# A change to a kernel

A Trainium2 kernel in Tile for eight cores. Each change is traced through the code before it is run; then its result is given, and at the end why.

## The inputs

From the reference program:

~~~python
kernel_name = 'mk_early_fusion_d1_tok_img1024_r4_38bcdd'
~~~

The reference program's inputs, by name, type and shape, before any split over the cores:

~~~text
x: bfloat16 [64, 3, 84, 84]
txt: bfloat16 [64, 77, 256]
L0_tok_W: bfloat16 [768, 256]
L0_attn_Wq: bfloat16 [256, 256]
L0_attn_Wk: bfloat16 [256, 256]
L0_attn_Wv: bfloat16 [256, 256]
L0_attn_gq: bfloat16 [16]
L0_attn_gk: bfloat16 [16]
L0_attn_Wo: bfloat16 [256, 256]
L0_attn_bo: bfloat16 [256]
L0_attn_ln_w: bfloat16 [256]
L0_attn_ln_b: bfloat16 [256]
L0_ffn_Wg: bfloat16 [256, 8]
L0_ffn_W1: bfloat16 [8, 256, 1024]
L0_ffn_b1: bfloat16 [8, 1024]
L0_ffn_W2: bfloat16 [8, 1024, 256]
L0_ffn_b2: bfloat16 [8, 256]
~~~

## The kernel

This version passes the check below. Lines that stand in the diff are not repeated here, as marked.

~~~python
import concourse.bass as bass
import concourse.tile as tile
from concourse import mybir
BF = mybir.dt.bfloat16
F16 = mybir.dt.float16
F32 = mybir.dt.float32
I32 = mybir.dt.int32
U32 = mybir.dt.uint32
ALU = mybir.AluOpType
ACT = mybir.ActivationFunctionType
AX = mybir.AxisListType
NB, T, NI, NT, D = 8, 102, 25, 77, 256
E, F, CAP = 8, 1024, 3264
GROUPS = [(0, 3), (3, 6), (6, 8)]
EPS = 1e-5
THRESH, SHARP = 0.29514, 15.0
SL = 128
Q = 4
def input_shard_spec():
    m = ("core_a", "core_b", "hbm")
    return {"x": (m, None, None, None), "txt": (m, None, None)}
def kernel(tc, ins, outs):
    nc = tc.nc
    V, S, G, PE, SP = nc.vector, nc.scalar, nc.gpsimd, nc.tensor, nc.sync
    x, txt, out = ins["x"], ins["txt"], outs[0]
    PSUM = bass.MemoryType.PSUM
    from contextlib import ExitStack
    es = ExitStack()
# ... lines 29 to 53 stand in the diff
                              reason="accumulation groups share a bank")
        def behind(later, earlier, why):
            tc.add_manual_dep(later.ins, earlier.ins.name,
# ... lines 57 to 87 stand in the diff
        b2 = cp.tile([E, D], BF, name="b2")
        W1 = cp.tile([128, E, 2, F], BF, name="W1")
        W2 = cp.tile([128, E, 8, D], BF, name="W2")
        b1r = cp.tile([4, E, 2, 128], BF, name="b1r")
        ident = cp.tile([128, 128], BF, name="ident")
        ones = cp.tile([128, 128], BF, name="ones")
        upper = cp.tile([128, 128], BF, name="upper")
        hsel = cp.tile([128, 8], BF, name="hsel")
        G.memset(ones[:], 1.0)
        G.affine_select(out=ident[:], in_=ones[:], pattern=[[-1, 128]], compare_op=ALU.is_equal, fill=0.0,
                        base=0, channel_multiplier=1)
        htmp = cp.tile([128, 8], BF, name="htmp")
        G.affine_select(out=htmp[:], in_=ones[:, :8], pattern=[[-16, 8]], compare_op=ALU.is_ge, fill=0.0,
# ... lines 101 to 107 stand in the diff
        lnb = cp.tile([128, 2], BF, name="lnb")
        V.tensor_copy(lnb[:], vps[:, 2:4])
        wqk = cp.tile([128, 2, 2, D], BF, name="wqk")
# ... lines 111 to 117 stand in the diff
                    mi = PE.matmul(bps[:, 2 * i + m:2 * i + m + 1], lhsT=wraw[n][:, k, 128 * m:128 * m + 128],
                                   rhs=lnb[:, k:k + 1], start=k == 0, stop=k == 1)
                    if i + m > 0 and k == 0:
                        after(mi, last)
# ... lines 122 to 139 stand in the diff
            for m in range(2):
                V.tensor_scalar(gsel[:, i, m, 16 * i + 8 * m:16 * i + 8 * m + 8], hsel[:], vT[:, 4 + i:5 + i], None, op0=ALU.mult)
        cb = cp.tile([128, 1], F32, name="cb")
        G.memset(cb[:], -0.5 * SHARP * THRESH)
        G.affine_select(out=upper[:], in_=ones[:], pattern=[[1, 128]], compare_op=ALU.is_gt, fill=0.0,
                        base=0, channel_multiplier=-1)
        iof = cp.tile([128, 128], F32, name="iof")
        G.iota(iof[:], pattern=[[1, 128]], base=0, channel_multiplier=0, allow_small_or_imprecise_dtypes=True)
        ioe = cp.tile([128, E], F32, name="ioe")
        G.iota(ioe[:], pattern=[[SL, E]], base=0, channel_multiplier=0, allow_small_or_imprecise_dtypes=True)
        io16 = cp.tile([128, 128], F16, name="io16")
        G.tensor_copy(io16[:], iof[:])
        onf = pre_p.tile([128, T], F32, name="onf")
        G.memset(onf[:], 1.0)
        shf = pre_p.tile([128, T], F32, name="shf")
        G.affine_select(out=shf[:], in_=onf[:], pattern=[[-1, T]], compare_op=ALU.is_equal, fill=0.0,
                        base=NI, channel_multiplier=1)
        shi = pre_p.tile([128, 4, NI], F32, name="shi")
        G.affine_select(out=shi[:], in_=onf[:, :NI].unsqueeze(1).broadcast_to([128, 4, NI]), pattern=[[-32, 4], [-1, NI]],
                        compare_op=ALU.is_equal, fill=0.0, base=0, channel_multiplier=1)
        trif = cp.tile([128, 8, 8], F32, name="trif")
        G.affine_select(out=trif[:], in_=onf[:, :64].rearrange("p (a b) -> p a b", a=8), pattern=[[1, 8], [-1, 8]],
                        compare_op=ALU.is_gt, fill=0.0, base=0, channel_multiplier=0)
        bsel = cp.tile([4, 4, SL], BF, name="bsel")
        G.affine_select(out=bsel[:], in_=ones[:4, :].unsqueeze(1).broadcast_to([4, 4, SL]), pattern=[[-1, 4], [0, SL]],
                        compare_op=ALU.is_equal, fill=0.0, base=0, channel_multiplier=1)
        RW = 3 * T + 128
        ress = [cp.tile([128, RW], F16, name=f"res{j}") for j in range(8)]
        for t_ in ress:
            G.memset(t_[:, 4 * T:], 0.0)
        xp = pre_p.tile([128, 3, 400], BF, name="xp")
        scr = nc.dram_tensor("patch_scr", [600, 256], BF)
        for c in range(3):
            o = xp[:, c, :].rearrange("p (pw pi pj) -> p pw pi pj", pi=5, pj=5)
            i = xs[:, c, :].rearrange("p (pi pj pw) -> p pw pi pj", pj=5, pw=16)
            if c < 2:
                V.tensor_copy(o, i)
            else:
# ... lines 178 to 183 stand in the diff
                SP.dma_start(out=bo[:], in_=ins["L0_attn_bo"][:].unsqueeze(0).broadcast_to([128, D])),
                SP.dma_start(out=wg[:], in_=ins["L0_ffn_Wg"][:, :].rearrange("(k p) e -> p k e", p=128)),
                SP.dma_start(out=b2[:], in_=ins["L0_ffn_b2"][:, :]),
                SP.dma_start(out=b1r[:], in_=ins["L0_ffn_b1"][:, :].rearrange("e (a f p) -> f e a p", a=2, p=128))]
        for w_ in rest:
            behind(w_, xst, "loads needed later queue behind the patches")
        for e in range(E):
# ... lines 191 to 197 stand in the diff
            r = slice(0, rows)
            V.tensor_scalar(ti[r], xv.bitcast(I32), 1, None, op0=ALU.logical_shift_right)
            V.tensor_scalar(y[r].bitcast(I32), ti[r], -1, 0x5F3759DF, op0=ALU.mult, op1=ALU.add)
            for _ in range(2):
                V.tensor_tensor(t[r], y[r], y[r], op=ALU.mult)
                V.scalar_tensor_tensor(t[r], t[r], -0.5, xv, op0=ALU.mult, op1=ALU.mult)
                V.scalar_tensor_tensor(y[r], t[r], 1.5, y[r], op0=ALU.add, op1=ALU.mult)
            return y
        def lnln(mv, rows, nb, tag):
            ab = wk.tile([128, 2, nb], F32, name="ab", tag=tag + "ab")
            r = slice(0, rows)
            V.tensor_scalar(ab[r, 0, :], mv[r, :, 1], EPS, None, op0=ALU.add)
            V.tensor_scalar(ab[r, 1, :], mv[r, :, 1], 1.0 + EPS, EPS * EPS, op0=ALU.mult, op1=ALU.add)
            y = rsqrt(ab[r].rearrange("p a b -> p (a b)"), rows, 2 * nb, tag)
            sc = wk.tile([128, nb], F32, name="sc", tag=tag + "sc")
            V.scalar_tensor_tensor(sc[r], ab[r, 1, :], 0.5, y[r, 0:nb], op0=ALU.mult, op1=ALU.mult)
            V.tensor_tensor(sc[r], sc[r], y[r, nb:2 * nb], op=ALU.mult)
            return y, sc
        x1T = cp.tile([128, 2, NB, T], BF, name="x1T")
        qp = cp.tile([128, 2, 2, NB, T], BF, name="qp")
        kk = cp.tile([128, 2, NB, T], BF, name="kk")
# ... lines 219 to 236 stand in the diff
        for b in range(NB):
# ... lines 238 to 271 stand in the diff
                                rawt[q][:, c, :].rearrange("p (b t) -> p b t", b=Q), op=ALU.mult)
# ... lines 273 to 292 stand in the diff
                for hf in range(2):
                    for bb in range(Q):
                        PE.matmul(ep_[32 * bb:32 * bb + 32, :D], lhsT=unT[:, hf, Q * q + bb, j:96:3], rhs=tw[:, 2 * j + hf, :],
                                  start=n == 0, stop=n == 5)
                    n += 1
            V.bn_stats(sti[:, q, :], ep_[:, :D])
            V.bn_aggr(mvi[:, q, :], sti[:, q, :])
        ri, sci = lnln(mvi, 128, 2, "li")
# ... lines 301 to 307 stand in the diff
                (V.tensor_copy if m == 0 else S.copy)(
                    x1T[:, m, Q * q:Q * q + Q, 0:NI], tp[:, 128 * m:128 * m + 128].rearrange("p (b t) -> p b t", b=Q)[:, :, :NI])
# ... lines 310 to 334 stand in the diff
                             start=False, stop=bb == Q - 1, skip_group_check=True)
        sc2 = cp.tile([128, NB, 2], F32, name="sc2")
        G.memset(sc2[:, :, 0], 1.0)
        V.tensor_copy(sc2[:T, :, 1], sps[:T, :NB])
        for q in range(2):
            for bb in range(Q):
                (V.tensor_copy if bb % 2 == 0 else S.copy)(H[0:NI, Q * q + bb, :], emb[q][32 * bb:32 * bb + NI, :D])
        for b in range(NB):
            G.tensor_tensor(H[:T, b, :], H[:T, b, :], bo[:T, :], op=ALU.add)
        early.close()
        late = es.enter_context(tc.tile_pool(name="late", bufs=2))
        evp = es.enter_context(tc.tile_pool(name="evp", bufs=3))
        GR = [{"gi": gi, "b0": b0, "nb": b1 - b0} for gi, (b0, b1) in enumerate(GROUPS)]
        state = {"acc": None}
        cnt = cp.tile([128, 16], F32, name="cnt")
        mv2 = cp.tile([128, NB, 2], F32, name="mv2")
# ... lines 351 to 357 stand in the diff
            for v in range(6):
                i, m = (0, v // 2) if v < 4 else (1, v - 4)
                mi = PE.matmul(vp[:T, 256:288], lhsT=qp[:, m, v % 2, b, :] if i == 0 else kk[:, m, b, :], rhs=gsel[:, i, m, :],
                               start=v == 0, stop=v == 5)
                if v == 0:
                    after(mi, last)
            V.tensor_tensor(gt[:T], vp[:T, 256:288].rearrange("p (a h) -> p a h", a=2),
# ... lines 365 to 374 stand in the diff
                res = ress[4 * (b % 2) + j]
                S.activation(res[:T, :4 * T], sp[:T, :4 * T], ACT.Tanh, bias=cb[:T, 0:1], scale=0.5 * SHARP)
                for s4 in range(4):
                    h = 8 * (s4 // 2) + 2 * j + s4 % 2
                    mi = PE.matmul(av[:, 16 * h:16 * h + 16], lhsT=res[:T, T * s4:T * s4 + 128], rhs=gv[:T, 16 * h:16 * h + 16],
                                   start=False, stop=(j == 3 and s4 == 3), skip_group_check=True)
# ... lines 381 to 391 stand in the diff
            st2 = wk.tile([128, 6], F32, name="st2", tag="st2")
            V.bn_stats(st2[:T, :], H[:T, b, :])
            V.bn_aggr(mv2[:T, b, :], st2[:T, :])
        def stage3(gd):
            gi, b0, nb = gd["gi"], gd["b0"], gd["nb"]
            acc = state["acc"]
            a2 = wk.tile([128, nb], F32, name="a2", tag="a2")
            V.tensor_scalar(a2[:T], mv2[:T, b0:b0 + nb, 1], EPS, None, op0=ALU.add)
# ... lines 400 to 414 stand in the diff
                        after(mi, last)
                    last = mi
            lg = wk.tile([128, nb, 8], F32, name="lg", tag="lg")
            V.tensor_copy(lg[:T].rearrange("p b e -> p (b e)"), lgp[:T, :8 * nb])
            mx = wk.tile([128, nb, 8], F32, name="mx", tag="mx")
            ix = wk.tile([128, nb, 8], U32, name="ix", tag="ix")
            for i in range(nb):
                V.max(mx[:T, i, :], lg[:T, i, :])
                V.max_index(ix[:T, i, :], mx[:T, i, :], lg[:T, i, :])
            ixf = wk.tile([128, nb, 2], F32, name="ixf", tag="ixf")
            V.tensor_copy(ixf[:T], ix[:T, :, 0:2])
            mk = cp.tile([128, nb, 24], BF, name=f"mk_{gi}")
            gd["mk"] = mk
            for kk in range(2):
                V.tensor_tensor(mk[:T, :, 8 * kk:8 * kk + 8], iof[:T, 0:8].unsqueeze(1).broadcast_to([T, nb, 8]),
                                ixf[:T, :, kk:kk + 1].broadcast_to([T, nb, 8]), op=ALU.is_equal)
            V.tensor_tensor(mk[:T, :, 16:24], mk[:T, :, 0:8], mk[:T, :, 8:16], op=ALU.add)
            d = wk.tile([128, nb, 8], F32, name="d", tag="d")
            V.tensor_tensor(d[:T], mx[:T, :, 0:1].broadcast_to([T, nb, 8]), lg[:T], op=ALU.subtract)
            th = wk.tile([128, nb, 8], F32, name="th", tag="th")
            S.activation(th[:T], d[:T], ACT.Tanh, scale=0.5)
            nu = wk.tile([128, nb, 8], F32, name="nu", tag="nu")
            V.tensor_scalar(nu[:T], th[:T], -1.0, 1.0, op0=ALU.mult, op1=ALU.add)
            V.tensor_scalar(th[:T], th[:T], 1.0, None, op0=ALU.add)
            V.reciprocal(th[:T], th[:T])
            V.tensor_tensor(nu[:T], nu[:T], th[:T], op=ALU.mult)
            z = wk.tile([128, nb], F32, name="z", tag="z")
            V.reduce_sum(z[:T], nu[:T], axis=AX.X)
            V.tensor_tensor(nu[:T], nu[:T], mk[:T, :, 8:16], op=ALU.mult)
            w12 = cp.tile([128, 2, nb], F32, name=f"w12_{gi}")
            gd["w12"] = w12
            V.reduce_sum(w12[:T, 1, :], nu[:T], axis=AX.X)
            V.tensor_scalar(z[:T], z[:T], 1e-9, 1.0, op0=ALU.mult, op1=ALU.add)
            V.tensor_tensor(z[:T], z[:T], w12[:T, 1, :], op=ALU.add)
            V.reciprocal(w12[:T, 0, :], z[:T])
            V.tensor_tensor(w12[:T, 1, :], w12[:T, 1, :], w12[:T, 0, :], op=ALU.mult)
            pre_ = wk.tile([128, nb + 1, 24], BF, name="pre_", tag="pre_")
            V.memset(pre_[:T, 0, :], 0.0)
            if acc is not None:
                V.tensor_copy(pre_[:T, 0, 0:16], acc)
            for i in range(nb):
                V.tensor_tensor(pre_[:T, i + 1, :], pre_[:T, i, :], mk[:T, i, :], op=ALU.add)
            state["acc"] = pre_[:T, nb, 0:16]
            PE_pp = lgp[:T, 32:32 + 24 * nb]
            mi = PE.matmul(PE_pp, lhsT=upper[:T, :T], rhs=mk[:T].rearrange("p b e -> p (b e)"), start=True, stop=False)
            after(mi, last)
            PE.matmul(PE_pp, lhsT=ones[:T, :T], rhs=pre_[:T, 0:nb, :].rearrange("p b e -> p (b e)"),
                      start=False, stop=True)
            lp = cp.tile([128, nb, 24], F32, name=f"lp_{gi}")
            gd["lp"] = lp
            V.tensor_copy(lp[:T].rearrange("p b e -> p (b e)"), PE_pp)
            pm = wk.tile([128, nb, 8], F16, name="pm", tag="pm")
            V.scalar_tensor_tensor(pm[:T], mk[:T, :, 16:24], -1000.0, lp[:T, :, 16:24], op0=ALU.mult, op1=ALU.add)
            V.tensor_scalar(pm[:T], pm[:T], 1000.0, None, op0=ALU.add)
            Sm = late.tile([128, nb, E, SL], BF, name="S_", tag="S_")
            gd["S"] = Sm
            for i in range(nb):
                V.tensor_tensor(Sm[:T, i, :, :], io16[:T, :SL].unsqueeze(1).broadcast_to([T, E, SL]),
                                pm[:T, i, :].unsqueeze(2).broadcast_to([T, E, SL]), op=ALU.is_equal)
            row = wk.tile([128, nb, 8], F32, name="row", tag="row")
            V.tensor_tensor(row[:T], lp[:T, :, 16:24], ioe[:T].unsqueeze(1).broadcast_to([T, nb, 8]), op=ALU.add)
            idf = wk.tile([128, 2, nb], F32, name="idf", tag="idf")
            rw = wk.tile([128, nb, 8], F32, name="rw", tag="rw")
            for kk_ in range(2):
                V.tensor_tensor(rw[:T], row[:T], mk[:T, :, 8 * kk_:8 * kk_ + 8], op=ALU.mult)
                V.reduce_sum(idf[:T, kk_, :], rw[:T], axis=AX.X)
            idx = cp.tile([128, 2, nb], U32, name=f"idx_{gi}")
            gd["idx"] = idx
            V.tensor_scalar(idx[:T], idf[:T], float(E * SL - 1), None, op0=ALU.min)
# ... lines 484 to 490 stand in the diff
            with tc.collective(replica_groups=[list(range(8))], shared_outs=[call[:]], sems=1) as cc:
                (rs,) = cc.sems
                cc.remote_dma_broadcast_einops(call[:], cnt[:], remote_sem=rs, repeat="R p f -> S p R f")
                cc.wait_inc(rs, 16, acquire=[call[:]])
            pid = V.partition_id()
            pre = cp.tile([128, 8, 16], F32, name="pre")
            V.tensor_tensor(pre[:], call[:], trif[:].rearrange("p a b -> p (a b)")[:, bass.ds(pid * 8, 8)].unsqueeze(2).broadcast_to([128, 8, 16]),
                            op=ALU.mult)
            off = cp.tile([128, 8], F32, name="off")
            V.reduce_sum(thr[:], pre[:].rearrange("p r e -> p e r"), axis=AX.X)
            V.reduce_sum(off[:], call[:, :, 0:8].rearrange("p r e -> p e r"), axis=AX.X)
# ... lines 502 to 512 stand in the diff
                        mi = PE.matmul(dp[:, e2, m, :], lhsT=x2[:T, i, 128 * m:128 * m + 128], rhs=Sm[:T, i, 2 * ep + e2, :],
                                       start=i == 0, stop=i == nb - 1)
                        if i == 0 and e2 + m > 0:
                            after(mi, last)
                        last = mi
# ... lines 518 to 529 stand in the diff
                        for m in range(2):
# ... lines 531 to 543 stand in the diff
            mk, lp, w12, thr = gd["mk"], gd["lp"], gd["w12"], state["thr"]
            kf = wk.tile([128, nb, 16], F32, name="kf", tag="kf")
            V.tensor_tensor(kf[:T], lp[:T, :, 0:16], thr[:T].unsqueeze(1).broadcast_to([T, nb, 16]), op=ALU.is_lt)
            V.tensor_tensor(kf[:T], kf[:T], mk[:T, :, 0:16], op=ALU.mult)
            for kk_ in range(2):
                V.tensor_tensor(kf[:T, :, 8 * kk_:8 * kk_ + 8], kf[:T, :, 8 * kk_:8 * kk_ + 8],
                                w12[:T, kk_, :].unsqueeze(2).broadcast_to([T, nb, 8]), op=ALU.mult)
            wt = cp.tile([128, nb, 2], F32, name=f"wt{gi}")
            gd["wt"] = wt
            V.reduce_sum(wt[:T], kf[:T].rearrange("p b (k e) -> p b k e", k=2), axis=AX.X)
# ... lines 554 to 564 stand in the diff
            gi, b0, nb = gd["gi"], gd["b0"], gd["nb"]
            wt, idx = gd["wt"], gd["idx"]
            for i in range(nb):
                fin = late.tile([128, D], BF, name="fin", tag="fin")
                for kk_ in range(2):
                    yk = late.tile([128, D], BF, name="yk", tag=f"yk{kk_}")
                    G.indirect_dma_start(out=yk[:T, :], out_offset=None, in_=gd["ydr"][:, :],
                                         in_offset=bass.IndirectOffsetOnAxis(ap=idx[:T, kk_, i:i + 1], axis=0))
                    V.scalar_tensor_tensor(H[:T, b0 + i, :] if kk_ == 0 else fin[:T, :], yk[:T, :], wt[:T, i, kk_:kk_ + 1],
                                           H[:T, b0 + i, :], op0=ALU.mult, op1=ALU.add)
                ev = evp.tile([128, 8, D], BF, name="ev", tag="ev")
                with tc.collective(replica_groups=[list(range(8))], shared_outs=[ev[:T]], sems=1) as cc:
                    (rs,) = cc.sems
                    cc.remote_dma_broadcast_einops(ev[:T], fin[:T, :], remote_sem=rs, repeat="R p f -> S p R f")
                    cc.wait_inc(rs, 16, acquire=[ev[:T]])
                ov = out[:, :, :].rearrange("(r b) t d -> t r b d", r=8)
                SP.dma_start(out=ov[0:96, :, b0 + i, :], in_=ev[0:96])
                S.dma_start(out=ov[96:T, :, b0 + i, :], in_=ev[96:T])
        for b in range(0, 3):
            stage2(b)
# ... lines 585 to 607 stand in the diff
~~~

## The check

Each version is built for the chip and then run in the instruction-level simulator with its race detector on. The run must end, and the outputs must be finite and agree with the reference within bounds. A version can fail by a data race, a semaphore race, a deadlock, NaN or inf, wrong values, a read of memory that it has not written, or a refusal by the build. The simulator fills memory that was never written with NaN and refuses most reads of bytes that still belong to an earlier tile. Tile gives a tile its slot at its first write; tiles of one tag take their slots in the order in which the code first writes them, while other ready work may be reordered; a deadlock over slots is found when the kernel is built.

## Change 1, to the kernel above

~~~diff
--- before.py
+++ after.py
@@ -29,25 +29,9 @@
     with es:
         cp = es.enter_context(tc.tile_pool(name="const", bufs=1))
         wk = es.enter_context(tc.tile_pool(name="work", bufs=2))
-        scp_ = es.enter_context(tc.tile_pool(name="scp", bufs=2, space=PSUM))
-        hpp = es.enter_context(tc.tile_pool(name="hpp", bufs=2, space=PSUM))
-        mmp = es.enter_context(tc.tile_pool(name="mmp", bufs=2, space=PSUM))
-        onep = es.enter_context(tc.tile_pool(name="onep", bufs=1, space=PSUM))
-        ybank = onep.tile([128, 2, 256], F32, name="ybank")
-        tbank = onep.tile([128, 4, 256], BF, name="tbank")
-        turn = {"y": 0, "t": 0}
-        def sct(name="sct"):
-            return scp_.tile([128, 512], F32, name=name, tag="sc")
-        def hpt(name="hpt"):
-            return hpp.tile([128, 512], F32, name=name, tag="hp")
-        def mmt(name="mmt"):
-            return mmp.tile([128, 512], F32, name=name, tag="mm")
-        def ypt(name="ypt"):
-            turn["y"] += 1
-            return ybank[:, turn["y"] % 2, :]
-        def tpt(name="tpt"):
-            turn["t"] += 1
-            return tbank[:, turn["t"] % 4, :]
+        psp = es.enter_context(tc.tile_pool(name="psp", bufs=8, space=PSUM))
+        def ps(name, shape=(128, 512), dt=F32):
+            return psp.tile(list(shape), dt, name=name, tag="ps")
         def after(later, earlier):
             tc.add_manual_dep(later.ins, earlier.ins.name,
                               mybir.DependencyInfo(mybir.DependencyClass.NoSync, mybir.DependencyReason.DATA),
@@ -57,31 +41,26 @@
                               mybir.DependencyInfo(mybir.DependencyClass.Sync, mybir.DependencyReason.DATA), reason=why)
         early = ExitStack()
         pre_p = early.enter_context(tc.tile_pool(name="early", bufs=1))
+        scr0 = nc.dram_tensor("patch_rows", [384, 400], BF)
+        for pi in range(5):
+            (SP if pi % 2 == 0 else S).dma_start(
+                out=scr0[:, 80 * pi:80 * pi + 80].rearrange("(q ph) w -> q ph w", ph=16),
+                in_=x[:, :, 16 * pi:16 * pi + 16, 0:80].rearrange("b c h w -> (b c) h w"))
+        Ht = pre_p.tile([NT, NB, D], BF, name="Ht")
+        G.dma_start(out=Ht[:], in_=txt[:, :, :].rearrange("b t d -> t b d"))
         xs = pre_p.tile([128, 3, 400], BF, name="xs")
-        n = 0
-        for a in range(3):
-            for pi in range(5):
-                (SP if n % 2 == 0 else S).dma_start(
-                    out=xs[:, a, 80 * pi:80 * pi + 80],
-                    in_=x[:, :, 16 * pi:16 * pi + 16, 0:80].rearrange("b c h w -> (b c) h w")[8 * a:8 * a + 8, :, :])
-                n += 1
-        Ht = pre_p.tile([NT, NB, D], BF, name="Ht")
-        SP.dma_start(out=Ht[:], in_=txt[:, :, :].rearrange("b t d -> t b d"))
+        SP.dma_start(out=xs[:], in_=scr0[:, :].rearrange("(a p) w -> p a w", p=128))
         wraw = {}
         for n in ("Wq", "Wk", "Wv", "Wo"):
             wraw[n] = cp.tile([128, 2, D], BF, name="r" + n)
         sv = cp.tile([128, 128], BF, name="sv")
-        G.memset(sv[:], 0.0)
-        S.dma_start(out=sv[0:2, :], in_=ins["L0_attn_ln_w"][:].rearrange("(k p) -> k p", p=128))
-        S.dma_start(out=sv[2:4, :], in_=ins["L0_attn_ln_b"][:].rearrange("(k p) -> k p", p=128))
-        S.dma_start(out=sv[4:5, :], in_=ins["L0_attn_gq"][:].unsqueeze(0).unsqueeze(0).broadcast_to([1, 8, 16]))
-        S.dma_start(out=sv[5:6, :], in_=ins["L0_attn_gk"][:].unsqueeze(0).unsqueeze(0).broadcast_to([1, 8, 16]))
+        V.memset(sv[:], 0.0)
+        G.dma_start(out=sv[0:2, :], in_=ins["L0_attn_ln_w"][:].rearrange("(k p) -> k p", p=128))
+        G.dma_start(out=sv[2:4, :], in_=ins["L0_attn_ln_b"][:].rearrange("(k p) -> k p", p=128))
         for n in ("Wq", "Wk"):
             S.dma_start(out=wraw[n][:], in_=ins["L0_attn_" + n][:, :].rearrange("(k p) d -> p k d", p=128))
         tw = pre_p.tile([128, 6, D], BF, name="tw")
-        SP.dma_start(out=tw[:], in_=ins["L0_tok_W"][:, :].rearrange("(k p) d -> p k d", p=128))
-        for n in ("Wv", "Wo"):
-            S.dma_start(out=wraw[n][:], in_=ins["L0_attn_" + n][:, :].rearrange("(k p) d -> p k d", p=128))
+        S.dma_start(out=tw[:], in_=ins["L0_tok_W"][:, :].rearrange("(k p) d -> p k d", p=128))
         H = cp.tile([128, NB, D], F32, name="H")
         bo = cp.tile([128, D], BF, name="bo")
         wg = cp.tile([128, 2, E], BF, name="wg")
@@ -101,7 +80,27 @@
                         base=0, channel_multiplier=1)
         G.affine_select(out=hsel[:], in_=htmp[:], pattern=[[16, 8]], compare_op=ALU.is_ge, fill=0.0,
                         base=15, channel_multiplier=-1)
-        vps = tpt("vps")
+        hall = pre_p.tile([32, 4, 128], BF, name="hall")
+        hall2 = pre_p.tile([32, 4, 128], BF, name="hall2")
+        on4 = ones[:32, :].unsqueeze(1).broadcast_to([32, 4, 128])
+        G.affine_select(out=hall[:], in_=on4, pattern=[[128, 4], [1, 128]], compare_op=ALU.is_ge, fill=0.0,
+                        base=0, channel_multiplier=-16)
+        G.affine_select(out=hall2[:], in_=hall[:], pattern=[[-128, 4], [-1, 128]], compare_op=ALU.is_ge, fill=0.0,
+                        base=15, channel_multiplier=16)
+        pk = pre_p.tile([32, 2, 16], F32, name="pk")
+        G.affine_select(out=pk[:], in_=ones[:32, :32].rearrange("p (j k) -> p j k", j=2), pattern=[[-1, 2], [-2, 16]],
+                        compare_op=ALU.is_equal, fill=0.0, base=0, channel_multiplier=1)
+        par = pre_p.tile([32, 2], F32, name="par")
+        V.reduce_sum(par[:], pk[:], axis=AX.X)
+        hrow = cp.tile([32, 6, 128], BF, name="hrow")
+        for v in range(6):
+            if v < 4:
+                V.tensor_scalar(hrow[:, v, :], hall2[:, v // 2, :], par[:, v % 2:v % 2 + 1], None, op0=ALU.mult)
+            else:
+                V.tensor_copy(hrow[:, v, :], hall2[:, v - 2, :])
+        G.dma_start(out=sv[4:5, :], in_=ins["L0_attn_gq"][:].unsqueeze(0).unsqueeze(0).broadcast_to([1, 8, 16]))
+        G.dma_start(out=sv[5:6, :], in_=ins["L0_attn_gk"][:].unsqueeze(0).unsqueeze(0).broadcast_to([1, 8, 16]))
+        vps = ps("vps", (128, 1024), BF)
         PE.transpose(vps[:, :8], sv[:8, :], ident[:8, :8])
         vT = cp.tile([128, 8], F32, name="vT")
         V.tensor_copy(vT[:], vps[:, :8])
@@ -111,7 +110,7 @@
         for i, n in enumerate(("Wq", "Wk")):
             for k in range(2):
                 V.tensor_scalar(wqk[:, k, i, :], wraw[n][:, k, :], vT[:, k:k + 1], None, op0=ALU.mult)
-        bps = ypt("bps")
+        bps = ps("bps")
         for i, n in enumerate(("Wq", "Wk")):
             for m in range(2):
                 for k in range(2):
@@ -122,18 +121,6 @@
                     last = mi
         bqk = cp.tile([128, 4], F32, name="bqk")
         V.tensor_copy(bqk[:], bps[:, :4])
-        hx = pre_p.tile([128, 6, 4, 8], BF, name="hx")
-        V.memset(hx[:], 0.0)
-        hrow = cp.tile([32, 6, 128], BF, name="hrow")
-        for v in range(6):
-            if v < 4:
-                V.tensor_copy(hx[:, v, v // 2, v % 2::2], hsel[:, v % 2::2])
-            else:
-                V.tensor_copy(hx[:, v, v - 2, :], hsel[:])
-        for v in range(6):
-            htp = tpt("htp")
-            PE.transpose(htp[:32, :128], hx[:, v, :, :].rearrange("p c h -> p (c h)"), ident[:])
-            V.tensor_copy(hrow[:, v, :], htp[:32, :128])
         gsel = cp.tile([128, 2, 2, 32], BF, name="gsel")
         V.memset(gsel[:], 0.0)
         for i in range(2):
@@ -178,6 +165,8 @@
                 S.copy(o, i)
         xst = SP.dma_start(out=scr[:, :].rearrange("r i -> (r i)").rearrange("(a p j) -> p a j", p=128, j=400), in_=xp[:])
         un = pre_p.tile([128, 5, 256], BF, name="un")
+        for n in ("Wv", "Wo"):
+            S.dma_start(out=wraw[n][:], in_=ins["L0_attn_" + n][:, :].rearrange("(k p) d -> p k d", p=128))
         und = SP.dma_start(out=un[:120, :, :], in_=scr[:, :].rearrange("(a p) i -> p a i", p=120))
         hl = G.dma_start(out=H[NI:T, :, :], in_=txt[:, :, :].rearrange("b t d -> t b d"))
         rest = [hl,
@@ -191,7 +180,7 @@
             for w_ in (SP.dma_start(out=W1[:, e, :, :], in_=ins["L0_ffn_W1"][e].rearrange("(k p) f -> p k f", p=128)),
                        SP.dma_start(out=W2[:, e, :, :], in_=ins["L0_ffn_W2"][e].rearrange("(f p) d -> p f d", p=128))):
                 behind(w_, und, "expert weights load behind the patches")
-        def rsqrt(xv, rows, n, tag, pool=None):
+        def rsqrt(xv, rows, n, tag, pool=None, V=V):
             y = (pool or wk).tile([128, n], F32, name="rs_y", tag=tag + "y")
             t = (pool or wk).tile([128, n], F32, name="rs_t", tag=tag + "t")
             ti = (pool or wk).tile([128, n], I32, name="rs_i", tag=tag + "i")
@@ -219,18 +208,18 @@
         def qkproj(w, cols, nb, half, t0, rawt, sqt, tag):
             for c in range(4):
                 i, m = c // 2, c % 2
-                ps = (sct if c % 2 == 0 else hpt)("qk")
+                pt = ps("qk")
                 for k in range(2):
-                    PE.matmul(ps[:, :cols], lhsT=wqk[:, k, i, 128 * m:128 * m + 128], rhs=x1T[:, k, half:half + nb, t0:t0 + w],
+                    PE.matmul(pt[:, :cols], lhsT=wqk[:, k, i, 128 * m:128 * m + 128], rhs=x1T[:, k, half:half + nb, t0:t0 + w],
                               start=k == 0, stop=k == 1)
-                S.activation(rawt[:, c, :], ps[:, :cols], ACT.Identity, bias=bqk[:, c:c + 1])
+                S.activation(rawt[:, c, :], pt[:, :cols], ACT.Identity, bias=bqk[:, c:c + 1])
                 V.tensor_tensor(sqt[:, c, :], rawt[:, c, :], rawt[:, c, :], op=ALU.mult)
-        def invnorm(ss, rows, n, tag):
+        def invnorm(ss, rows, n, tag, eng):
             sm = pre_p.tile([128, n], F32, name="sm", tag=tag + "sm")
             V.tensor_scalar(sm[:rows], ss, 2.0 ** -100, None, op0=ALU.add)
-            y = rsqrt(sm[:rows], rows, n, tag, pre_p)
+            y = rsqrt(sm[:rows], rows, n, tag, pre_p, eng)
             rn = pre_p.tile([128, n], BF, name="rn", tag=tag + "rn")
-            V.tensor_scalar(rn[:rows], y[:rows], 1e12, None, op0=ALU.min)
+            eng.tensor_scalar(rn[:rows], y[:rows], 1e12, None, op0=ALU.min)
             return rn
         stt_ = wk.tile([128, NB, 6], F32, name="stt_", tag="stt_")
         mvt = wk.tile([128, NB, 2], F32, name="mvt", tag="mvt")
@@ -238,34 +227,38 @@
             V.bn_stats(stt_[:NT, b, :], Ht[:, b, :])
             V.bn_aggr(mvt[:NT, b, :], stt_[:NT, b, :])
         rt, sct_ = lnln(mvt, NT, NB, "lt")
-        for b in range(NB):
-            x1 = wk.tile([128, D], BF, name="x1", tag="x1")
-            V.tensor_scalar(x1[:NT], Ht[:, b, :], mvt[:NT, b, 0:1], rt[:NT, NB + b:NB + b + 1], op0=ALU.subtract, op1=ALU.mult)
-            tp = tpt("x1p")
+        for q in range(2):
+            tp = ps("x1p", (128, 2, Q, 128), BF)
+            for bb in range(Q):
+                b = Q * q + bb
+                x1 = wk.tile([128, D], BF, name="x1", tag="x1", bufs=4)
+                V.tensor_scalar(x1[:NT], Ht[:, b, :], mvt[:NT, b, 0:1], rt[:NT, NB + b:NB + b + 1], op0=ALU.subtract, op1=ALU.mult)
+                for m in range(2):
+                    PE.transpose(tp[:, m, bb, :NT], x1[:NT, 128 * m:128 * m + 128], ident[:NT, :NT])
             for m in range(2):
-                PE.transpose(tp[:, 128 * m:128 * m + NT], x1[:NT, 128 * m:128 * m + 128], ident[:NT, :NT])
-            S.copy(x1T[:, :, b, NI:T], tp.rearrange("p (m t) -> p m t", m=2)[:, :, :NT])
-        rawt, sst = [], mmt("sst")
+                (S.copy if m == 0 else V.tensor_copy)(x1T[:, m, Q * q:Q * q + Q, NI:T], tp[:, m, :, :NT])
+        rawt, rnt = [], []
         last = None
         for q in range(2):
             raw = pre_p.tile([128, 4, Q * NT], BF, name=f"raw{q}")
             sq = pre_p.tile([128, 4, Q * NT], BF, name="sq", tag=f"sq{q}")
             rawt.append(raw)
             qkproj(NT, Q * NT, Q, Q * q, NI, raw, sq, f"t{q}")
+            sst = ps("sst")
             for bb in range(Q):
                 for c in range(4):
-                    o0 = 128 * q + 32 * bb + 8 * c
+                    o0 = 32 * bb + 8 * c
                     mi = PE.matmul(sst[:NT, o0:o0 + 8], lhsT=sq[:, c, NT * bb:NT * bb + NT], rhs=hsel[:], start=True, stop=True)
-        rnt = invnorm(sst[:NT, :256], NT, 256, "it")
-        for q in range(2):
-            tp = mmp.tile([32, Q, NT + 1], BF, name="rnp", tag="mm")
+            rnt.append(invnorm(sst[:NT, :128], NT, 128, f"it{q}", V if q == 0 else G))
+        for q in range(2):
+            tp = ps("rnp", (128, Q, 256), BF)[:32]
             for bb in range(Q):
-                PE.transpose(tp[:, bb, :NT], rnt[:NT, 128 * q + 32 * bb:128 * q + 32 * bb + 32], ident[:NT, :NT])
+                PE.transpose(tp[:, bb, :NT], rnt[q][:NT, 32 * bb:32 * bb + 32], ident[:NT, :NT])
             rnT = wk.tile([32, Q, NT], BF, name="rnT", tag="rnT")
             S.copy(rnT[:], tp[:, :, :NT])
             for v in range(6):
                 c = v // 2 if v < 4 else v - 2
-                rb = (sct if v % 2 == 0 else hpt)("rb")
+                rb = ps("rb")
                 PE.matmul(rb[:, :Q * NT], lhsT=hrow[:, v, :], rhs=rnT[:].rearrange("h b t -> h (b t)"), start=True, stop=True)
                 o = (qp[:, v // 2, v % 2, :, :] if v < 4 else kk[:, v - 4, :, :])[:, Q * q:Q * q + Q, NI:T]
                 V.tensor_tensor(o, rb[:, :Q * NT].rearrange("p (b t) -> p b t", b=Q),
@@ -273,20 +266,15 @@
         unT = pre_p.tile([128, 2, NB, 96], BF, name="unT")
         G.memset(unT[:, :, :, 75:96], 0.0)
         for hf in range(2):
+            tp = ps("ups", (128, 1024), BF)
             for a in range(5):
-                tp = tpt("ups")
-                PE.transpose(tp[:, :120], un[:120, a, 128 * hf:128 * hf + 128], ident[:120, :120])
-                u = 120 * a
-                while u < 120 * a + 120:
-                    b, r0 = u // 75, u % 75
-                    ln = min(75 - r0, 120 * a + 120 - u)
-                    (V.tensor_copy if hf == 0 else S.copy)(unT[:, hf, b, r0:r0 + ln], tp[:, u - 120 * a:u - 120 * a + ln])
-                    u += ln
+                PE.transpose(tp[:, 120 * a:120 * a + 120], un[:120, a, 128 * hf:128 * hf + 128], ident[:120, :120])
+            (V.tensor_copy if hf == 0 else S.copy)(unT[:, hf, :, :75], tp[:, :600].rearrange("p (b u) -> p b u", b=NB))
         sti = wk.tile([128, 2, 6], F32, name="sti", tag="sti")
         mvi = wk.tile([128, 2, 2], F32, name="mvi", tag="mvi")
         emb = []
         for q in range(2):
-            ep_ = mmt("emb")
+            ep_ = ps("emb")
             emb.append(ep_)
             n = 0
             for j in range(3):
@@ -301,7 +289,7 @@
         for q in range(2):
             x1 = wk.tile([128, D], BF, name="x1i", tag="x1i")
             V.tensor_scalar(x1[:], emb[q][:, :D], mvi[:, q, 0:1], ri[:, 2 + q:3 + q], op0=ALU.subtract, op1=ALU.mult)
-            tp = tpt("x1ip")
+            tp = ps("x1ip", (128, 1024), BF)
             for m in range(2):
                 PE.transpose(tp[:, 128 * m:128 * m + 128], x1[:, 128 * m:128 * m + 128], ident[:])
             for m in range(2):
@@ -310,25 +298,25 @@
         rawi = pre_p.tile([128, 4, NB * NI], BF, name="rawi")
         sqi = pre_p.tile([128, 4, NB * NI], BF, name="sqi")
         qkproj(NI, NB * NI, NB, 0, 0, rawi, sqi, "i")
-        ssi = ypt("ssi")
+        ssi = ps("ssi")
         for q in range(2):
             for c in range(4):
                 PE.matmul(ssi[:100, 32 * q + 8 * c:32 * q + 8 * c + 8], lhsT=sqi[:, c, 100 * q:100 * q + 100], rhs=hsel[:],
                           start=True, stop=True)
-        rni = invnorm(ssi[:100, :64], 100, 64, "ii")
-        tp = tpt("rnp")
+        rni = invnorm(ssi[:100, :64], 100, 64, "ii", V)
+        tp = ps("rnpi", (128, 1024), BF)
         for q in range(2):
             PE.transpose(tp[:32, 100 * q:100 * q + 100], rni[:100, 32 * q:32 * q + 32], ident[:100, :100])
         rnTi = wk.tile([32, 200], BF, name="rnTi", tag="rnTi")
         V.tensor_copy(rnTi[:], tp[:32, :200])
         for v in (0, 1, 4, 2, 3, 5):
             c = v // 2 if v < 4 else v - 2
-            rb = (sct if v % 2 == 0 else hpt)("rbi")
+            rb = ps("rbi")
             PE.matmul(rb[:, :NB * NI], lhsT=hrow[:, v, :], rhs=rnTi[:], start=True, stop=True)
             o = (qp[:, v // 2, v % 2, :, :] if v < 4 else kk[:, v - 4, :, :])[:, :, 0:NI]
             V.tensor_tensor(o, rb[:, :NB * NI].rearrange("p (b t) -> p b t", b=NB),
                             rawi[:, c, :].rearrange("p (b t) -> p b t", b=NB), op=ALU.mult)
-        sps = ypt("sps")
+        sps = ps("sps")
         mi = PE.matmul(sps[:T, 0:NB], lhsT=shf[:NT, :], rhs=sct_[:NT, :], start=True, stop=False, skip_group_check=True)
         for bb in range(Q):
             last = PE.matmul(sps[:NI, bb:NB:Q], lhsT=shi[:, bb, :], rhs=sci[:, :],
@@ -351,7 +339,7 @@
         def stage2(b):
             gt = wk.tile([128, 2, 16], F32, name="gt", tag="gt")
             gv = wk.tile([128, D], BF, name="gv", tag="gv")
-            vp = mmt("vp")
+            vp = ps("vp")
             for k in range(2):
                 last = PE.matmul(vp[:T, :D], lhsT=x1T[:, k, b, :], rhs=wraw["Wv"][:, k, :], start=k == 0, stop=k == 1)
             n = 0
@@ -365,10 +353,10 @@
                             sc2[:T, b, :].unsqueeze(2).broadcast_to([T, 2, 16]), op=ALU.mult)
             V.tensor_tensor(gv[:T].rearrange("p (h d) -> p h d", d=16), vp[:T, :D].rearrange("p (h d) -> p h d", d=16),
                             gt[:T, 1, :].unsqueeze(2).broadcast_to([T, 16, 16]), op=ALU.mult)
-            av = mmt("av")
+            av = ps("av")
             PE.matmul(av[:, :D], lhsT=ones[:T, :], rhs=gv[:T, :], start=True, stop=False, skip_group_check=True)
             for j in range(4):
-                sp = sct("sp")
+                sp = ps("sp")
                 for m in range(2):
                     PE.matmul(sp[:T, 2 * T * m:2 * T * m + 2 * T], lhsT=kk[32 * j:32 * j + 32, m, b, :],
                               rhs=qp[32 * j:32 * j + 32, m, :, b, :], start=True, stop=True)
@@ -381,11 +369,11 @@
             coll = wk.tile([128, D], BF, name="coll", tag="coll")
             V.tensor_tensor(coll[:T].rearrange("p (h d) -> p h d", d=16), av[:T, :D].rearrange("p (h d) -> p h d", d=16),
                             gt[:T, 0, :].unsqueeze(2).broadcast_to([T, 16, 16]), op=ALU.mult)
-            tp = tpt("cp")
+            tp = ps("cp", (128, 1024), BF)
             for m in range(2):
                 PE.transpose(tp[:, 128 * m:128 * m + T], coll[:T, 128 * m:128 * m + 128], ident[:T, :T])
             cT = wk.tile([128, 2, T], BF, name="cT", tag="cT")
-            V.tensor_copy(cT[:], tp.rearrange("p (m t) -> p m t", m=2)[:, :, :T])
+            V.tensor_copy(cT[:], tp[:, :256].rearrange("p (m t) -> p m t", m=2)[:, :, :T])
             for k in range(2):
                 PE.matmul(av[:T, 256:512], lhsT=cT[:, k, :], rhs=wraw["Wo"][:, k, :], start=k == 0, stop=k == 1)
             V.tensor_tensor(H[:T, b, :], H[:T, b, :], av[:T, 256:512], op=ALU.add)
@@ -400,15 +388,15 @@
             r2 = rsqrt(a2[:T], T, nb, "ln2")
             x2 = cp.tile([128, nb, D], BF, name=f"x2_{gi}")
             gd["x2"] = x2
-            lgp = mmt("lgp")
+            lgp = ps("lgp")
             for i in range(nb):
                 V.tensor_scalar(x2[:T, i, :], H[:T, b0 + i, :], mv2[:T, b0 + i, 0:1], r2[:T, i:i + 1],
                                 op0=ALU.subtract, op1=ALU.mult)
-                tp = tpt("x2p")
+                tp = ps("x2p", (128, 1024), BF)
                 for m in range(2):
                     PE.transpose(tp[:, 128 * m:128 * m + T], x2[:T, i, 128 * m:128 * m + 128], ident[:T, :T])
                 x2T = wk.tile([128, 2, T], BF, name="x2T", tag="x2T")
-                V.tensor_copy(x2T[:], tp.rearrange("p (m t) -> p m t", m=2)[:, :, :T])
+                V.tensor_copy(x2T[:], tp[:, :256].rearrange("p (m t) -> p m t", m=2)[:, :, :T])
                 for k in range(2):
                     mi = PE.matmul(lgp[:T, 8 * i:8 * i + 8], lhsT=x2T[:, k, :], rhs=wg[:, k, :], start=k == 0, stop=k == 1)
                     if i > 0 and k == 0:
@@ -484,7 +472,7 @@
         def exchange():
             thr = cp.tile([128, 16], F32, name="thr")
             state["thr"] = thr
-            cps = mmt("cps")
+            cps = ps("cps")
             PE.matmul(cps[:, :16], lhsT=ones[:T, :], rhs=state["acc"], start=True, stop=True)
             V.tensor_copy(cnt[:], cps[:, :16])
             call = cp.tile([128, 8, 16], F32, name="call")
@@ -502,11 +490,11 @@
             V.tensor_tensor(thr[:, 8:16], thr[:, 8:16], off[:], op=ALU.add)
             V.tensor_scalar(thr[:], thr[:], -1.0, float(CAP), op0=ALU.mult, op1=ALU.add)
         hTs = [late.tile([128, 8, SL], BF, name=f"hT{j}", bufs=1) for j in range(3)]
-        def expert_pair(gd, ep, dpt):
+        def expert_pair(gd, ep):
             gi, nb, x2, Sm = gd["gi"], gd["nb"], gd["x2"], gd["S"]
             if ep == 0:
                 gd["ydr"] = nc.dram_tensor(f"y_rows{gi}", [E * SL, D], BF)
-            dp = dpt("dp")[:].rearrange("p (a m s) -> p a m s", a=2, m=2)
+            dp = ps("dp")[:].rearrange("p (a m s) -> p a m s", a=2, m=2)
             for e2 in range(2):
                 for m in range(2):
                     for i in range(nb):
@@ -518,12 +506,13 @@
             xe = late.tile([128, 2, 2, SL], BF, name="xe", tag="xe")
             V.tensor_copy(xe[:], dp)
             y = late.tile([128, 2, D], BF, name="y", tag="y")
+            yp = ps("yp", (128, 2, D))
             for e2 in range(2):
                 e = 2 * ep + e2
                 hT = hTs[state.setdefault("hn", 0) % 3]
                 state["hn"] += 1
                 for a in range(2):
-                    hp = hpt("hp")
+                    hp = ps("hp")
                     PE.matmul(hp[:], lhsT=b1r[:, e, a, :], rhs=bsel[:].rearrange("j i s -> j (i s)"),
                               start=True, stop=False, skip_group_check=True)
                     for f in range(4):
@@ -531,13 +520,12 @@
                             PE.matmul(hp[:, SL * f:SL * f + SL], lhsT=W1[:, e, m, 128 * (4 * a + f):128 * (4 * a + f) + 128],
                                       rhs=xe[:, e2, m, :], start=False, stop=(f == 3 and m == 1), skip_group_check=True)
                     S.activation(hT[:, 4 * a:4 * a + 4, :].rearrange("p f s -> p (f s)"), hp[:], ACT.Gelu)
-                yp = ypt("yp")
                 for f in range(8):
-                    mi = PE.matmul(yp, lhsT=hT[:, f, :], rhs=W2[:, e, f, :], start=f == 0, stop=f == 7)
+                    mi = PE.matmul(yp[:, e2, :], lhsT=hT[:, f, :], rhs=W2[:, e, f, :], start=f == 0, stop=f == 7)
                     if f == 0 and "ylast" in state:
                         after(mi, state["ylast"])
                 state["ylast"] = mi
-                (S.copy if e2 == 0 else V.tensor_copy)(y[:, e2, :], yp)
+            S.copy(y[:], yp[:])
             SP.dma_start(out=gd["ydr"][256 * ep:256 * ep + 256, :].rearrange("(e s) d -> s e d", e=2), in_=y[:])
         def weights(gd):
             gi, b0, nb = gd["gi"], gd["b0"], gd["nb"]
@@ -554,11 +542,11 @@
             wf = wk.tile([128, nb, 8], BF, name="wf", tag="wf")
             V.tensor_tensor(wf[:T], kf[:T, :, 0:8], kf[:T, :, 8:16], op=ALU.add)
             for i in range(nb):
-                wp = tpt("wp")
+                wp = ps("wp", (128, 1024), BF)
                 PE.transpose(wp[:E, :T], wf[:T, i, :], ident[:T, :T])
                 wT = wk.tile([8, T], BF, name="wT", tag="wT")
                 V.tensor_copy(wT[:], wp[:E, :T])
-                op = mmt("op")
+                op = ps("op")
                 PE.matmul(op[:T, :D], lhsT=wT[:, :], rhs=b2[:, :], start=True, stop=True)
                 V.tensor_tensor(H[:T, b0 + i, :], op[:T, :D], H[:T, b0 + i, :], op=ALU.add)
         def combine(gd):
@@ -585,23 +573,23 @@
         stage3(GR[0])
         for b in range(3, 6):
             stage2(b)
-            expert_pair(GR[0], b - 3, mmt)
+            expert_pair(GR[0], b - 3)
         stage3(GR[1])
         for b in range(6, 8):
             stage2(b)
             if b == 6:
-                expert_pair(GR[0], 3, mmt)
+                expert_pair(GR[0], 3)
         stage3(GR[2])
         exchange()
         weights(GR[0])
         for ep in range(4):
-            expert_pair(GR[1], ep, sct)
+            expert_pair(GR[1], ep)
             if ep == 0:
                 combine(GR[0])
                 weights(GR[1])
                 weights(GR[2])
         for ep in range(4):
-            expert_pair(GR[2], ep, sct)
+            expert_pair(GR[2], ep)
             if ep == 1:
                 combine(GR[1])
         combine(GR[2])
~~~

### Trace

1. Hunks in order.
- Pools: four PSUM pools and the shared ybank/tbank go; one pool `psp`, tag "ps", 8 slots.
- Loads: x goes through DRAM `patch_rows` [384,400] into xs; Ht and sv load on G; sv is cleared on V; tw, Wv and Wo move.
- hrow is built from hall, hall2, pk, par instead of transposes.
- vps, bps and hx change; `rsqrt` gains parameter V; `invnorm` gains eng.
- x1 transposes are batched by four; sst and invnorm are done per q, with G for q=1.
- The ups transposes are batched by five; emb, x1ip, ssi, rnpi, rbi and sps move to "ps".
- stage2, stage3, exchange, expert_pair and weights use "ps"; yp becomes one tile for both experts with one S.copy.

2. PSUM size. (128,512) F32 is 2048 bytes per partition. (128,1024) BF, (128,2,Q,128) BF with 2*4*128 elements, (128,Q,256) BF with 4*256 elements, and (128,2,D) F32 are all 2048 too. Eight slots of one bank are 16 KiB, which is all of PSUM, and no other PSUM pool is left. It fits exactly.

3. Slots: can the single tag lock up? The long holders are emb[0] and emb[1], written before x1ip and last read by the H copies after sps. Between them come 2 x1ip, 4 qk, ssi, rnpi, 6 rbi and sps. Each of these is released by its own evacuation, and six slots remain. Under strict rotation ssi would want emb[0]'s slot, but the H copies depend only on emb and H, not on ssi, so they are ready work. In stage3 lgp is held over nb-1 x2p tiles, each freed by its x2T copy. In expert_pair dp is freed by the xe copy; yp is first written after the first two hp, and each hp is freed by its Gelu. Stage2 holds vp, av, then sp in turn. No cycle appears.

4. Patches: does `patch_rows` give the same xs? Formerly partition p of block a held row 8a+p//16 of (b c), line p%16. Now row q*16+ph sits at a=row//128, p=row%128, with q=8a+p//16 and ph=p%16. For pi=4 the columns are 320..399, and 24*16=384 rows are filled. Five writers on two queues are followed by one SP read; queue order would not order them, as the Trainium skill says for DMA in "DMA: Bandwidth & Descriptors". The read is of the same DRAM tensor, as with scr and ydr, so the tracked accesses make it wait on all five.

5. sv: `V.memset(sv[:], 0.0)` precedes four G DMAs that overlap it, two of them traced after hrow and before the transpose of rows 0:8. Rows 6 and 7 come from the memset, so all eight rows are written.

6. hrow. hall keeps -16p+128c+f >= 0; hall2 keeps 15+16p-128c-f >= 0, so hall2 is 1 exactly where 128c+f lies in 16p..16p+15, that is p=8c+f//16. Old hx transposed gave row 8c+h, feature f, 1 where f//16=h. par[p,j] sums p=j+2k for k 0..15, which is 1 when p and j share parity, and 8c+h has h's parity. v=0: chunk 0, even heads; v=3: chunk 1, odd heads; v=5: chunk 3, all. It matches the old table. pk reads BF and writes F32 on G; the values 0 and 1 convert exactly.

7. Text x1. x1 has 4 slots. tp[:, m, bb, :77] starts at element 512m+128bb, 4-byte aligned; with 77 elements the odd last one zeroes slot 77, per the transpose rule of the skill page "PSUM — Partial Sum Buffer". Slot 77 is never read. S reads m=0 and V reads m=1 in one bank: is that a collision? Both read one tile, and the bank tracker serialises two engines in a tensor. x1T[:, m, 4q:4q+4, 25:102] is [128,4,77] on both sides.

8. sst. o0 runs 0..120 by 8, so 128 columns all have a writer before `sst[:NT, :128]` is read. Each matmul starts and stops, so clearing bits loses nothing.

9. invnorm on G for q=1. Does G touch PSUM? The line reading ss stays `V.tensor_scalar(sm[:rows], ss, ...)`; sm, y, t, ti and rn are SBUF. In rsqrt, G now runs tensor_scalar with logical_shift_right on I32, mult/add on I32, tensor_tensor, and scalar_tensor_tensor. Exact integer or fp32 arithmetic both give a usable seed, since fp32 rounding near 2^30 costs at most tens of units in a guess that two Newton steps refine. Whether G accepts the 32-bit shift and scalar_tensor_tensor the Trainium skill does not say; nothing printed refuses them. Default `V=V` binds at definition, so lnln and stage3 keep V. Tags it0 and it1 are distinct, so rnt[0] and rnt[1] coexist with bufs=1. Consecutive G operations have tracked dependencies.

10. rnp: `[:32]` gives a [32,4,256] view; transposes of rnt[q][:77, 32bb:32bb+32] write [32,77], matching the old columns 128q+32bb. The copy reads :77 only.

11. ups: tp[:, 120a:120a+120] for a=4 ends at 600, start 960 bytes, even counts. 600=8*75, so "(b u)" gives b=u//75, as the old loop did. Columns 75:96 keep the G memset. The bank is read after all five transposes.

12. yp. e2=0 fills columns 0..255, e2=1 fills 256..511 of one bank. e2=1's start clears the whole bank's bits; if it ran between e2=0's f=0 and f=7, a partial sum would be lost. `after(mi, state["ylast"])` puts e2=1's first matmul behind e2=0's f=7, and TensorE matmuls complete in program order, as "TensorE: Matmul & The Clock Gate" says. Data stays intact, and S.copy reads both halves after both groups.

13. Remaining names. expert_pair is called without dpt everywhere; qkproj's local is pt, so `ps` is not shadowed; no sct, hpt, mmt, ypt or tpt call survives. `tp[:, :256].rearrange("p (m t) -> p m t", m=2)` reads 128m..128m+101, which are written. bps and lgp keep their ordering edges. The SBUF growth (hall, hall2, pk, par, one KiB for x1, less hx) is under 3 KiB, with large weights summing far under the partition.

14. Forecast. No wrong index, unwritten read or missing wait was found. The riskiest new access is rsqrt on G: its operands are all SBUF because the sm line stays on V, though operand legality is the residual doubt. The riskiest ordering, yp's two groups in one bank, is closed by the ylast edge. The version is expected to pass, with a build refusal as the main alternative.

Verdict before the run: it passes the check (chance of passing: 70 in 100).

### Result

The version was refused by the build.

~~~text
AssertionError: tensor_scalar on nc.gpsimd: op0=logical_shift_right and op1=bypass must each be one of bypass, add, subtract, mult, max, min, is_equal, is_gt, is_ge, is_le, is_lt, the Pool engine's TENSOR_SCALAR op set (neuron-cc: NCC_IXCG966 "Instruction engine check failed (Pool)"; a bit-vector op pair is a Vector-engine-only form there, NCC_IBIR766). not_equal and the bit-vector ops run on nc.vector.tensor_scalar; divide, pow, mod and abs_max on neither engine's tensor_scalar
~~~

## Why change 1 failed

Another version passed the same check. Against the failing version:

~~~diff
--- before.py
+++ after.py
@@ -185,12 +185,17 @@
             t = (pool or wk).tile([128, n], F32, name="rs_t", tag=tag + "t")
             ti = (pool or wk).tile([128, n], I32, name="rs_i", tag=tag + "i")
             r = slice(0, rows)
-            V.tensor_scalar(ti[r], xv.bitcast(I32), 1, None, op0=ALU.logical_shift_right)
-            V.tensor_scalar(y[r].bitcast(I32), ti[r], -1, 0x5F3759DF, op0=ALU.mult, op1=ALU.add)
+            nc.vector.tensor_scalar(ti[r], xv.bitcast(I32), 1, None, op0=ALU.logical_shift_right)
+            nc.vector.tensor_scalar(y[r].bitcast(I32), ti[r], -1, 0x5F3759DF, op0=ALU.mult, op1=ALU.add)
             for _ in range(2):
                 V.tensor_tensor(t[r], y[r], y[r], op=ALU.mult)
-                V.scalar_tensor_tensor(t[r], t[r], -0.5, xv, op0=ALU.mult, op1=ALU.mult)
-                V.scalar_tensor_tensor(y[r], t[r], 1.5, y[r], op0=ALU.add, op1=ALU.mult)
+                if V is G:
+                    V.tensor_tensor(t[r], t[r], xv, op=ALU.mult)
+                    V.tensor_scalar(t[r], t[r], -0.5, 1.5, op0=ALU.mult, op1=ALU.add)
+                    V.tensor_tensor(y[r], t[r], y[r], op=ALU.mult)
+                else:
+                    V.scalar_tensor_tensor(t[r], t[r], -0.5, xv, op0=ALU.mult, op1=ALU.mult)
+                    V.scalar_tensor_tensor(y[r], t[r], 1.5, y[r], op0=ALU.add, op1=ALU.mult)
             return y
         def lnln(mv, rows, nb, tag):
             ab = wk.tile([128, 2, nb], F32, name="ab", tag=tag + "ab")
~~~

The change gives `rsqrt` an engine parameter, `def rsqrt(xv, rows, n, tag, pool=None, V=V)`. `invnorm` passes its own choice through it in `y = rsqrt(sm[:rows], rows, n, tag, pre_p, eng)`, and the text loop calls `invnorm` with `V if q == 0 else G`. For q=1 the name `V` inside `rsqrt` is therefore `nc.gpsimd`, and its first instruction, `V.tensor_scalar(ti[r], xv.bitcast(I32), 1, None, op0=ALU.logical_shift_right)`, becomes a Pool instruction.

The rule comes from the message: Pool's tensor_scalar takes only bypass, add, subtract, mult, max, min and five comparisons, and bit-vector ops belong to `nc.vector`. The reported pair, logical_shift_right with bypass, is exactly that line with its second op absent. In the kernel before the change `V` was always `nc.vector` there.

The repair's `nc.vector.tensor_scalar(ti[r], ...)` cures the fault by moving the shift to the Vector engine whatever `V` is. Its neighbour, the mult and add on `y[r].bitcast(I32)`, moves too, though both of its ops are on the printed list. The `if V is G` branch replaces `scalar_tensor_tensor` on Pool with tensor_tensor and tensor_scalar. Whether Pool would have refused that form is not run, since the build stopped at the shift.

On a chip. The build refuses this version, so no program exists and nothing reaches a chip.

The trace in hindsight. Step 9 reached the line and listed "tensor_scalar with logical_shift_right on I32" among the operations moved to G. It then wrote "the Trainium skill does not say; nothing printed refuses them", which treats not having found a rule as permission. The printed code did give cause for more weight: passing `G` through the parameter `V` moves every instruction in `rsqrt`, a body written for one engine, and neither the kernel nor the diff otherwise puts a bitwise op or `scalar_tensor_tensor` on `G`. The Trainium skill describes raw-bit shifts on the page about DVE scalar operands, as Vector behaviour. The exact op list appears in the message; the code alone made refusal likely rather than certain. Step 14 named operand legality as the remaining doubt, but 70 percent was too high. Step 9's remark on fp32 rounding in the seed is beside the point, because the build stopped at the shift, before the mult and add that it concerns. Step 9 named `scalar_tensor_tensor` as the other doubt; the passing version no longer has it on Pool.

To carry over. When a change passes an engine into a shared helper, check every op in the helper's body against that engine's op set; a bit-vector op such as `logical_shift_right` in tensor_scalar belongs on `nc.vector`, not on Pool.
